# A change to a kernel

A Trainium2 kernel in raw Bass. Each change is traced through the code before it is run; then its result is given, and at the end why.

## The inputs

The reference program's inputs, by name, type and shape:

~~~text
L0_attn_a_x: float32 [1, 1024, 256]
L0_attn_a_wq: float32 [256, 16, 128]
L0_attn_a_wk: float32 [256, 16, 128]
L0_attn_a_wv: float32 [256, 16, 128]
L0_attn_a_wo: float32 [16, 128, 256]
L0_attn_a_q_scale: float32 [128]
L0_attn_a_k_scale: float32 [128]
L0_attn_b_w_attn: float32 [256, 768]
L0_attn_b_b_attn: float32 [768]
L0_attn_b_w_proj: float32 [256, 256]
L0_attn_b_b_proj: float32 [256]
L0_ffn_gate_w: float32 [16, 256]
L0_ffn_w1: float32 [16, 176, 256]
L0_ffn_w2: float32 [16, 256, 176]
L0_ffn_w3: float32 [16, 176, 256]
L0_ffn_sw1: float32 [352, 256]
L0_ffn_sw2: float32 [256, 352]
L0_ffn_sw3: float32 [352, 256]
~~~

## The kernel

This version passes the check below. Parts that the changes do not touch are left out, as marked.

~~~python
from contextlib import ExitStack
import numpy as np
import concourse.bass as bass
from concourse import mybir
F32 = mybir.dt.float32
F32R = mybir.dt.float32r
BF16 = mybir.dt.bfloat16
I32 = mybir.dt.int32
ALU = mybir.AluOpType
ACT = mybir.ActivationFunctionType
AX = mybir.AxisListType
ds = bass.ds
P = 128
N = 1024
E = 256
NT = N // P
NE = E // P
HA, DA = 16, 128
HB, DB = 16, 16
EXPERTS, INTER = 16, 176
# ... lines 21 to 27 left out
LN_EPS = 1e-5
RMS_EPS = 1e-6
MASKED = -1e30
ROUND = float(ROWS) * 2.0 ** 23
class Chain:
    def __init__(self, eng, sem):
        self.eng, self.sem, self.base, self.n = eng, sem, 0, 0
    def begin(self, base):
        self.base, self.n = base, 0
    def __call__(self, ins):
        ins.then_inc(self.sem, 1)
        self.n += 1
        self.eng.wait_ge(self.sem, self.base + self.n)
def after(eng, sem, value):
    if isinstance(value, int) and value <= 0:
        return
    eng.wait_ge(sem, value)
def own_slot(eng, met):
# ... lines 46 to 134 stand in the diff
        if gate is not None:
            self.key, self.shifted = mk.sb("key", [P, NT]), mk.sb("shifted", [P, NT, EXPERTS])
    def begin(self, m):
# ... lines 138 to 144 stand in the diff
        self.nc.gpsimd.memset(self.minus_half[:, :], -0.5).then_inc(self.half_set, 1)
        pool.wait_ge(self.half_set, 1)
    def variance(self, chain, u):
        for t in (2 * u, 2 * u + 1):
            last = self.nc.vector.bn_aggr(self.mv[:, t, :], self.m.stats[:, t, :])
        chain(last)
        two = slice(2 * u, 2 * u + 2)
        self.nc.vector.tensor_scalar(self.veps[:, two], self.mv[:, two, 1], LN_EPS, None, ALU.add)\
            .then_inc(self.var_ready, 1)
    def root(self, pool, u):
        pool.wait_ge(self.var_ready, u + 1)
        two = slice(2 * u, 2 * u + 2)
        self.nc.gpsimd.tensor_tensor(self.rstd[:, two], self.veps[:, two], self.minus_half[:, :], ALU.pow)\
            .then_inc(self.rstd_ready, 1)
    def even_row(self, dve, u):
        dve.wait_ge(self.rstd_ready, u + 1)
        t, two = 2 * u, slice(2 * u, 2 * u + 2)
        self.nc.vector.scalar_tensor_tensor(out=self.shift[:, two], in0=self.mv[:, two, 0], scalar=-1.0,
                                            in1=self.rstd[:, two], op0=ALU.mult, op1=ALU.mult)\
            .then_inc(self.shift_set, 1)
        self.nc.vector.tensor_scalar(self.xn[:, t, :], self.m.x[:, t, :], self.mv[:, t, 0:1],
                                     self.rstd[:, t:t + 1], ALU.subtract, ALU.mult).then_inc(self.even_set, 1)
    def odd_row(self, act, u):
        act.wait_ge(self.shift_set, u + 1)
        t = 2 * u + 1
        self.nc.scalar.activation(self.xn[:, t, :], self.m.x[:, t, :], ACT.Identity, bias=self.shift[:, t:t + 1],
                                  scale=self.rstd[:, t:t + 1]).then_inc(self.odd_set, 1)
    def turn(self, pe, u, bank):
        pe.wait_ge(self.even_set, u + 1)
        pe.wait_ge(self.odd_set, u + 1)
        for e in range(NE):
            for j in range(2):
                last = self.nc.tensor.transpose(bank[:, e, j * P:(j + 1) * P],
                                                self.xn[:, 2 * u + j, e * P:(e + 1) * P], self.m.ident[:, :])
        last.then_inc(self.turned, 1)
    def high(self, act, u, bank, plain):
        act.wait_ge(self.turned, u + 1)
        if plain:
            self.nc.scalar.activation(self.m.xnt[:, :, self.pair(u)], bank, ACT.Copy)
        self.nc.scalar.activation(self.m.xnt_hi[:, :, self.pair(u)], bank, ACT.Copy).then_inc(self.hi_set, 1)
# ... lines 185 to 191 stand in the diff
            for e in range(NE):
                last = self.nc.tensor.matmul(out[:, t * EXPERTS:(t + 1) * EXPERTS],
                                             self.m.xnt[:, e, t * P:(t + 1) * P], self.gate[:, e, :],
                                             start=e == 0, stop=e == NE - 1)
        last.then_inc(self.logits, 1)
    def less_max(self, dve, out):
        dve.wait_ge(self.logits, NT // 2)
        lg = out[:, 0:NT * EXPERTS].rearrange("p (t e) -> p t e", e=EXPERTS)
        self.nc.vector.tensor_reduce(self.key[:, :], lg, AX.X, ALU.max).then_inc(self.key_set, 1)
        dve.wait_ge(self.key_set, 1)
        self.nc.vector.tensor_tensor(self.shifted[:, :, :], lg,
                                     self.key[:, :].unsqueeze(2).broadcast_to([P, NT, EXPERTS]), ALU.subtract)
def three(nc, out, w_hi, w_lo, x_hi, x_lo, start, stop, **kw):
# ... lines 205 to 211 stand in the diff
    w_raw = [sb(f"w_raw{i}", [P, NE, C3]) for i in range(2)]
    w_hi = sb("w_hi", [P, NE, C3], F32R)
    w_lo = sb("w_lo", [P, NE, C3], F32R)
    wo_raw = sb("wo_raw", [P, HA, E])
# ... lines 216 to 224 left out
    def load_first(sp):
        sp.dma_start(w_raw[0][:, :, :], w_qkv[0]).then_inc(w_in[0], 16)
        sp.dma_start(w_raw[1][:, :, :], w_qkv[1]).then_inc(w_in[1], 16)
        sp.dma_start(scales[:, 0:1], q_scale).then_inc(const_in, 16)
        sp.dma_start(scales[:, 1:2], k_scale).then_inc(const_in, 16)
        sp.dma_start(wo_raw[:, :, :], w_o).then_inc(const_in, 16)
        for tile, src in ((m.rank[:, :], rank), (m.pieces[:, :], pieces), (m.dest[:, :, :], dest),
                          (spare_ids[:, :], spare)):
            sp.dma_start(tile, src).then_inc(const_in, 16)
    def first_high(act):
        act.wait_ge(w_in[0], 16)
        nc.scalar.activation(w_hi[:, :, :], w_raw[0][:, :, :], ACT.Copy).then_inc(first_hi, 1)
# ... lines 237 to 245 stand in the diff
    msq = sb("msq", [P, NT, 2])
    minus_half = sb("minus_half", [P, NT])
    rrms = sb("rrms", [P, NT, 2])
    qk_hi = [sb(f"qk_hi{i}", [P, 2, N], F32R) for i in range(2)]
# ... lines 250 to 260 left out
    s_ps = [ps(f"s_ps{i}", [P, N]) for i in range(2)]
# ... lines 262 to 264 left out
    half_set = sem("half_set")
# ... lines 266 to 289 left out
    chain_sem = sem("chain")
    xs_cleared, zeros_set = sem("xs_cleared"), sem("zeros_set")
    blank = m.xnt[:, :, :].rearrange("p e n -> p (e n)")[:, 0:4 * W].rearrange("p (k c) -> p k c", k=4)
# ... lines 293 to 300 left out
        head(HA - 1, 1, False)
    def last_bank(j):
        return s_ps[0] if j % 2 else mm_ps
    norm.begin(m.inner(scope, "an"))
# ... lines 305 to 315 stand in the diff
                for k in range(4):
                    dst = rows[k::4].rearrange("b p c -> p b c")
                    sp.dma_start(dst, blank[:, k:k + 1, :].broadcast_to([P, dst.shape[1], W]))\
                        .then_inc(xs_cleared, 16)
            with sp.Fori(1, PAIRS) as i:
                for c in range(2):
                    sp.wait_ge(w_split, i * 2 + (c - 1))
                    sp.dma_start(w_raw[c][:, :, :],
                                 w_qkv[ds(i * 2 + c, 1)].rearrange("a p e c -> (a p) e c")).then_inc(w_in[c], 16)
            sp.wait_ge(xs_cleared, 16 * 8)
        @block.gpsimd
        def _(pool):
            def split_w(h, c):
# ... lines 329 to 333 left out
                pool.wait_ge(pool_chain.sem, pool_chain.base + pool_chain.n)
                nc.gpsimd.tensor_tensor(w_lo[:, :, :], w_raw[c][:, :, :], f32(w_hi[:, :, :]),
                                        ALU.subtract).then_inc(w_split, 1)
            pool_chain = Chain(pool, half_set)
            def prep_batch(p, b):
                tiles = slice(4 * b, 4 * b + 4)
                pool.wait_ge(ms_ready, p * 2 + (b + 1))
                nc.gpsimd.tensor_tensor(rrms[:, tiles, :].rearrange("p t c -> p (t c)"),
                                        msq[:, tiles, :].rearrange("p t c -> p (t c)"),
                                        minus_half[:, :], ALU.pow).then_inc(rr_ready, 1)
                pool.wait_ge(rr_ready, p * 2 + (b + 1))
                qk = qkv[:, tiles, 0:2 * DA].rearrange("p t (c d) -> p t c d", d=DA)
                nc.gpsimd.tensor_tensor(qk, qk, rrms[:, tiles, :].unsqueeze(3).broadcast_to([P, 4, 2, DA]),
                                        ALU.mult).then_inc(qk_scaled, 1)
            def prep_v(p, c):
# ... lines 349 to 354 stand in the diff
            nc.gpsimd.memset(minus_half[:], -0.5).then_inc(half_set, 1)
            pool_chain.n = 1
            pool.wait_ge(half_set, 1)
            prep_batch(0, 0)
# ... lines 359 to 364 stand in the diff
                after(pool, op_mm, h * 4)
                own_slot(pool, met)
                nc.gpsimd.tensor_copy(wo_hi[:, :], wo_raw[:, ds(h, 1), :].rearrange("p a e -> p (a e)"))\
                    .then_inc(half_set, 1)
                pool_chain.n += 1
                pool.wait_ge(half_set, pool_chain.base + pool_chain.n)
                own_slot(pool, met)
                nc.gpsimd.tensor_tensor(wo_lo[:, :], wo_raw[:, ds(h, 1), :].rearrange("p a e -> p (a e)"),
                                        f32(wo_hi[:, :]), ALU.subtract).then_inc(wo_split, 1)
            def head(h, par, prep, i=None):
                first = isinstance(h, int) and h == 0
                pool_chain.begin(base + h * 2 - (0 if first else 1))
                if not first:
# ... lines 378 to 399 left out
        def _(act):
            def qkv_tile(p, i):
                act.wait_ge(qkv_mm, p * 8 + (i + 1))
                if i == 0:
                    after(act, qk_t, p * 4)
                    after(act, v_lo_out, p)
                nc.scalar.activation(qkv[:, i, :], bank_of(p, i)[:, 0:C3], ACT.Copy).then_inc(qkv_out, 1)
# ... lines 407 to 414 left out
            def v_out(p, c):
                act.wait_ge(qkv_out, p * 8 + 8)
                after(act, pv_mm, (p - 1) * 8)
                nc.scalar.activation(v_hi[c][:, :, :], qkv[:, :, 2 * DA:C3], ACT.Copy).then_inc(v_hi_out, 1)
# ... lines 419 to 426 left out
            def pt_out(g, t):
                J = t // 2
                for a in range(2):
# ... lines 430 to 432 left out
                    nc.scalar.activation(pt_hi[J % 2][:, 4 * a:4 * a + 4, (t % 2) * P:(t % 2 + 1) * P],
                                         t_ps[a][:, :, :], ACT.Copy).then_inc(p_hi_out, 1)
# ... lines 435 to 439 left out
            def head(h, par, prep):
                static = isinstance(h, int)
                for t in range(NT):
                    g = h * 8 + t
                    first = static and h == 0
                    if prep and t < 4:
                        qkv_tile(h + 1, 2 * t)
                    if not (first and t == 0):
# ... lines 448 to 452 left out
                    if prep and t < 4:
                        qkv_tile(h + 1, 2 * t + 1)
                    if t % 2 == 0 and not (first and t < 4):
                        j = (t // 2 + 2) % 4
                        o_out(h * 4 + (t // 2 - 2), j)
                    if prep and t in (3, 5):
# ... lines 459 to 467 stand in the diff
            exp_of(0, 0, 0, 0)
            each_head(act, head)
            pt_out(8 * HA - 1, NT - 1)
            o_out(4 * HA - 2, 2)
            o_out(4 * HA - 1, 3)
            norm.odd_row(act, 0)
            norm.odd_row(act, 1)
            norm.high(act, 0, turn_bank[0], True)
            norm.high(act, 1, turn_bank[1], True)
            norm.odd_row(act, 2)
            norm.high(act, 2, turn_bank[2], True)
            norm.odd_row(act, 3)
            norm.high(act, 3, turn_bank[3], True)
        @block.vector
        def _(dve):
            chain = Chain(dve, chain_sem)
# ... lines 484 to 491 left out
            def mean_squares(p, b):
                tiles = slice(4 * b, 4 * b + 4)
                nc.vector.tensor_scalar(msq[:, tiles, :], ssq[:, tiles, :], 1.0 / DA, RMS_EPS,
                                        ALU.mult, ALU.add).then_inc(ms_ready, 1)
            def qk_out(p, c, b):
                for r in range(2):
                    dve.wait_ge(qk_hi_out, p * 4 + (2 * b + r + 1))
                    cols = slice(512 * b, 512 * (b + 1))
                    nc.vector.scalar_tensor_tensor(
                        out=qk_lo[c][:, r, cols], in0=t_ps[r][:, :, :].rearrange("p a b -> p (a b)"),
                        scalar=scales[:, r:r + 1], in1=f32(qk_hi[c][:, r, cols]),
                        op0=ALU.mult, op1=ALU.subtract).then_inc(qk_lo_out, 1)
# ... lines 504 to 508 left out
            def pt_out(g, t):
                for a in range(2):
                    dve.wait_ge(p_hi_out, g * 2 + (a + 1))
                    where = (slice(None), slice(4 * a, 4 * a + 4), slice((t % 2) * P, (t % 2 + 1) * P))
                    nc.vector.tensor_tensor(pt_lo[t // 2 % 2][where], t_ps[a][:, :, :],
                                            f32(pt_hi[t // 2 % 2][where]), ALU.subtract).then_inc(p_lo_out, 1)
            def o_out(J, j):
                dve.wait_ge(o_hi_out, J + 1)
                cols = slice(2 * P * j, 2 * P * (j + 1))
                nc.vector.tensor_tensor(ot_lo[:, cols], pv_ps[:, 0:2 * P], f32(ot_hi[:, cols]),
                                        ALU.subtract).then_inc(o_lo_out, 1)
# ... lines 520 to 531 left out
            def head(h, par, prep):
                first = isinstance(h, int) and h == 0
                chain.begin(base + h * 16)
                for t in range(NT):
# ... lines 536 to 538 left out
                    if t >= 4 and not first:
# ... lines 540 to 542 left out
                    if not (first and t == 0):
                        pt_out(g - 1, (t - 1) % NT)
                    if t == 0 and not first:
                        invert(h - 1, 1 - par)
                    if prep and t < 4:
                        squares(h + 1, 2 * t + 1)
                        if t % 2:
                            mean_squares(h + 1, t // 2)
                    if t % 2 == 0 and not (first and t < 4):
# ... lines 552 to 557 stand in the diff
                    mean_squares(0, i // 4)
            for b in range(2):
                qk_out(0, 0, b)
            max_of(0, 0)
            base = chain.n
            each_head(dve, head)
            def statistics(j):
                dve.wait_ge(op_out, 4 * HA - 3 + j)
                for t in (2 * j, 2 * j + 1):
                    last = nc.vector.bn_stats(m.stats[:, t, :], m.x[:, t, :])
# ... lines 568 to 589 left out
        def _(pe):
            def qkv_tile(p, i):
                if i == 0:
                    pe.wait_ge(w_split, p + 1)
                    after(pe, op_out, (p - 2) * 4)
                    after(pe, qkv_out, p * 8)
                elif isinstance(p, int) and p == 0:
                    after(pe, qkv_out, i - 1)
                else:
                    pe.wait_ge(qkv_out, p * 8 + i)
                for e in range(NE):
                    rows = slice(i * P, (i + 1) * P)
                    last = three(nc, bank_of(p, i)[:, 0:C3], m.xnt_hi[:, e, rows], m.xnt_lo[:, e, rows],
                                 w_hi[:, e, :], w_lo[:, e, :], e == 0, e == NE - 1)
                last.then_inc(qkv_mm, 1)
# ... lines 605 to 615 left out
            def scores(g, t, c):
                after(pe, s_exp, g - 1)
                for half in range(2):
                    cols = slice(512 * half, 512 * (half + 1))
# ... lines 620 to 656 left out
            def head(h, par, prep):
                first = isinstance(h, int) and h == 0
                for t in range(NT):
# ... lines 660 to 671 left out
                    if not (first and t == 0):
# ... lines 673 to 676 left out
                    if not (first and t < 3):
                        s = t - 3
                        j = (s // 2) % 4
                        pv_head[0] = h if s >= 0 else h - 1
                        pv_half(h * 4 + s // 2, j, s % 2, par if s >= 0 else 1 - par)
                    if prep and t < 4:
# ... lines 683 to 690 stand in the diff
            scores(0, 0, 0)
            each_head(pe, head)
            transpose_p(8 * HA - 1, NT - 1, None)
            pv_head[0] = HA - 1
# ... lines 695 to 702 left out
            norm.turn(pe, 0, turn_bank[0])
# ... lines 704 to 710 left out
def mixture(nc, scope, tag, m, w13, w2a, w2b, shared, rows0, norm, front=None, more=(), store=None):
    more = dict(more)
    mk = m.inner(scope, tag)
    sb, ps, sem = mk.sb, mk.ps, mk.sem
# ... lines 715 to 731 left out
    xn = rows_sb[0][:, :, 0:E]
    x_ps = [ps("x_ps0", [P, 512])]
    G = [P, NT, EXPERTS]
# ... lines 735 to 780 left out
    x_out, stored, chain_sem = sem("x_out"), sem("stored"), sem("chain")
# ... lines 782 to 799 left out
    with nc.Block() as block:
# ... lines 801 to 870 left out
        def _(act):
            nc.scalar.activation(rows_sb[1][:, :, 0:E], xn, ACT.Copy).then_inc(rows_copied, 1)
# ... lines 873 to 877 left out
            def shared_high(t):
                act.wait_ge(h_t, t + 1)
                after(act, y_mm, t - 1)
                nc.scalar.activation(ht_hi[t % 2][:, :, :].rearrange("p a b -> p (a b)"), h_ps[0][:, 0:3 * P],
                                     ACT.Copy).then_inc(h_hi_out, 1)
# ... lines 883 to 904 left out
            def y_of(b, c):
# ... lines 906 to 909 left out
                nc.scalar.activation(y_b[c][:, :], y_ps[c][:, 0:E], ACT.Copy).then_inc(b_y_out, 1)
# ... lines 911 to 913 left out
            def first_weights(b, c):
# ... lines 915 to 918 left out
                nc.scalar.activation(w13_b[c % 2][:, 0, :, :].rearrange("p k c -> p (k c)"),
                                     w13_sb[:, ds(e, 1), :, :].rearrange("p a k c -> p (a k c)"),
                                     ACT.Copy).then_inc(first_w13, 1)
# ... lines 922 to 957 left out
        def _(dve):
            chain = Chain(dve, chain_sem)
            V = nc.vector
            rank = m.rank[:, :].unsqueeze(1).broadcast_to(G)
# ... lines 962 to 972 left out
            V.tensor_tensor(chosen[:, :, :], pick[:, 0], pick[:, 1], ALU.add).then_inc(chosen_set, 1)
# ... lines 974 to 999 left out
            def set_weights():
# ... lines 1001 to 1007 left out
                V.tensor_tensor(top[:, :, :], picked[:, :, :], rtotal[:, :].unsqueeze(1).broadcast_to([P, 2, NT]),
                                ALU.mult).then_inc(tops_set, 1)
            def shared_hidden(t):
# ... lines 1011 to 1014 left out
                V.tensor_tensor(hidden[q][:, 0:F], gated[q][:, :], up_ps[q][1][:, 0:F], ALU.mult).then_inc(h_out, 1)
            def shared_low(t):
                q = t % 2
                dve.wait_ge(h_hi_out, t + 1)
                V.tensor_tensor(ht_lo[q][:, :, :].rearrange("p a b -> p (a b)"), h_ps[0][:, 0:3 * P],
                                f32(ht_hi[q][:, :, :]).rearrange("p a b -> p (a b)"),
                                ALU.subtract).then_inc(h_lo_out, 1)
            def shared_add(t):
                dve.wait_ge(y_mm, t + 1)
                V.tensor_tensor(m.x[:, t, :], m.x[:, t, :], y_ps[t % 2][:, 0:E], ALU.add).then_inc(y_out, 1)
# ... lines 1025 to 1114 left out
        def _(pe):
# ... lines 1116 to 1162 left out
            def x_t(b, c):
                pe.wait_ge(xg_in[c], 16 * (b // 4) + 16 if isinstance(b, int) else (b - c) * 4 + 16)
                after(pe, b_xt_out, b - 1)
                for e in range(NE):
                    cols = slice(e * P, (e + 1) * P)
# ... lines 1168 to 1181 left out
            def h_tr(b, c):
# ... lines 1183 to 1185 left out
                for k in range(2):
                    cols = slice(k * P, (k + 1) * P)
# ... lines 1188 to 1238 left out
def attention_b(nc, scope, m, w, b_values, w_proj, b_proj, o_sb, wp_hi, wp_lo):
    mk = m.inner(scope, "b")
    GH, GROUPS, VW, VS = 4, 4, 32, DB + 1
    HALF, C = NT // 2, N // 2
    KM, KS = 3 * DB, 3 * DB + 2
    wp_raw, out_bias = mk.sb("wp_raw", [P, NE, E]), mk.sb("out_bias", [P, E])
    with ExitStack() as inner:
# ... lines 1246 to 1295 left out
        FIRST = lead[0]
# ... lines 1297 to 1299 left out
        for k, (_, c) in enumerate(TASKS):
# ... lines 1301 to 1320 left out
        turn = [("max", i) for i in range(FIRST)]
# ... lines 1322 to 1325 left out
        before = {u: turn[n - 3] if n >= 3 else None for n, u in enumerate(turn)}
# ... lines 1327 to 1348 left out
        least, high, parts_set = ak.sem("least"), ak.sem("high"), ak.sem("parts_set")
# ... lines 1350 to 1359 left out
        with nc.Block() as block:
            @block.sync
            def _(sp):
                sp.dma_start(v_bias[:, :], b_values.broadcast_to([P, E])).then_inc(vb_in, 16)
                sp.wait_ge(ones_set, 1)
                for r in range(2):
                    sp.dma_start(f32(kst[64 * r + KM:64 * r + KS, :, :]),
                                 two_ones[:, :].unsqueeze(1).broadcast_to([2, HB // 2, N])).then_inc(ones_in, 16)
                def first_keys(half, landed):
                    cols = slice(half * C, (half + 1) * C)
                    sp.wait_ge(qk_hi_out, 2 * half + 2)
                    for p in range(2):
                        for r in range(2):
                            for k in range(2):
                                row_move(sp, p, r, kst, k, f32(k_hi[0]), cols, landed[p])
                def pair(p):
                    c = p // 4
                    sp.wait_ge(qk_lo_out, 4 * c + 4)
                    for r in range(2):
                        for k, piece in enumerate((f32(q_hi[c]), q_lo[c], f32(q_hi[c]))):
                            row_move(sp, p, r, qst, k, piece, slice(0, N), pair_in[p])
                        for k, piece in enumerate((f32(k_hi[c]), f32(k_hi[c]), k_lo[c])):
                            row_move(sp, p, r, kst, k, piece, slice(0, N), pair_in[p])
                first_keys(0, early_in)
                first_keys(1, pair_in)
                for p in range(2, HB // 2):
                    pair(p)
                sp.dma_start(wp_raw[:, :, :], w_proj).then_inc(wp_in, 16)
                sp.dma_start(out_bias[:, :], b_proj.broadcast_to([P, E])).then_inc(wp_in, 16)
            @block.gpsimd
            def _(pool):
# ... lines 1391 to 1403 left out
                def cut(s):
                    pool.wait_ge(st_exp, s + 1)
                    where = heads_of(s, slice(0, P)).rearrange("p r i w -> p (i r) w")
                    nc.gpsimd.affine_select(out=where, in_=where, compare_op=ALU.is_ge, fill=0.0, base=0,
                                            pattern=[[0, where.shape[1]], [1, P]], channel_multiplier=-1)\
                        .then_inc(st_cut, 1)
                def first_lows(half, landed):
                    cols = slice(half * C, (half + 1) * C)
# ... lines 1412 to 1445 left out
            def _(act):
                def first_queries(half, landed):
                    cols = slice(half * C, (half + 1) * C)
# ... lines 1449 to 1453 left out
                for n in range(8):
                    hi, _, col, half = chunks[n]
# ... lines 1456 to 1491 left out
            def _(dve):
                for n in range(8):
                    hi, lo, col, half = chunks[n]
                    cols = slice(half * C, (half + 1) * C)
# ... lines 1496 to 1499 left out
                def max_of(i):
# ... lines 1501 to 1507 left out
                    if TASKS[k][1] and i == END[k] - 1:
                        dve.wait_ge(max_out, END[k])
                        low, other = (neg[:, k, j].rearrange("p t i r -> p t (i r)") for j in range(2))
# ... lines 1511 to 1545 left out
            def _(pe):
                def project(n):
                    after(pe, qk_lo_out, n - 5)
                    _, _, col, half = chunks[n]
                    cols, ch = slice(half * C, (half + 1) * C), slice(col * P, (col + 1) * P)
# ... lines 1551 to 1561 left out
                def slot_free(unit):
                    was = before[unit]
                    if was is None:
                        pe.wait_ge(qk_lo_out, 4 + 2 * turn.index(unit))
# ... lines 1566 to 1672 left out
def out_projection(nc, m, o_sb, wp_hi, wp_lo, norm, load_weights, zero_rows, load_rest):
    with ExitStack() as inner:
# ... lines 1675 to 1681 left out
        chain_sem = ok.sem("chain")
        norm.begin(ok.inner(inner, "bon"))
        with nc.Block() as block:
            @block.sync
            def _(sp):
                load_weights(sp)
                load_rest(sp)
            @block.gpsimd
            def _(pool):
                norm.halves(pool)
                zero_rows(pool)
                for u in range(4):
                    norm.root(pool, u)
            @block.scalar
            def _(act):
                for u in range(4):
                    act.wait_ge(o_t, u + 1)
                    nc.scalar.activation(ot_hi[:, :, 2 * P * u:2 * P * (u + 1)], o_ps[u][:, :, :], ACT.Copy)\
                        .then_inc(hi_out, 1)
                for u in range(4):
                    norm.odd_row(act, u)
                    norm.high(act, u, o_ps[u][:, :, :], True)
            @block.vector
            def _(dve):
                chain = Chain(dve, chain_sem)
                def low(u):
                    dve.wait_ge(hi_out, u + 1)
                    cols = slice(2 * P * u, 2 * P * (u + 1))
                    nc.vector.tensor_tensor(ot_lo[:, :, cols], o_ps[u][:, :, :], f32(ot_hi[:, :, cols]),
                                            ALU.subtract).then_inc(lo_out, 1)
                def add(t):
                    dve.wait_ge(y_mm, t + 1)
                    nc.vector.tensor_tensor(m.x[:, t, :], m.x[:, t, :], y_ps[t % 2][:, 0:E], ALU.add).then_inc(y_out, 1)
# ... lines 1715 to 1735 left out
            def _(pe):
                def turn(u):
                    for e in range(NE):
                        for j in range(2):
                            last = nc.tensor.transpose(o_ps[u][:, e, j * P:(j + 1) * P],
                                                       o_sb[:, 2 * u + j, e * P:(e + 1) * P], m.ident[:, :])
                    last.then_inc(o_t, 1)
# ... lines 1743 to 1762 left out
class SharedExpert:
    def __init__(self, m):
        self.hi13, self.lo13 = m.sb("s13_hi", [P, NE, 2 * F], F32R), m.sb("s13_lo", [P, NE, 2 * F], F32R)
        self.gate = m.sb("gate", [P, NE, EXPERTS])
        self.hi2, self.lo2 = m.sb("s2_hi", [P, 3, E], F32R), m.sb("s2_lo", [P, 3, E], F32R)
    def steps(self, nc, m, gate, s13, s2a, s2b):
        raw13, raw2 = m.sb("s13_raw", [P, NE, 2 * F]), m.sb("s2_raw", [P, 3, E])
        loaded, hi_set, lo_set = m.sem("s_loaded"), m.sem("s_hi_set"), m.sem("s_lo_set")
        parts = [(raw13[:, :, :], self.hi13[:, :, :], self.lo13[:, :, :]),
                 (raw2[:, 0:2, :], self.hi2[:, 0:2, :], self.lo2[:, 0:2, :]),
                 (raw2[0:F3, 2, :], self.hi2[0:F3, 2, :], self.lo2[0:F3, 2, :])]
        def load(sp):
            for (raw, _, _), src in zip(parts, (s13, s2a, s2b)):
                sp.dma_start(raw, src).then_inc(loaded, 16)
            sp.dma_start(self.gate[:, :, :], gate).then_inc(loaded, 16)
        def split(pool):
            pool.wait_ge(loaded, 64)
            for raw, hi, _ in parts:
                nc.gpsimd.tensor_copy(hi, raw).then_inc(hi_set, 1)
            pool.wait_ge(hi_set, 3)
            for raw, hi, lo in parts:
                nc.gpsimd.tensor_tensor(lo, raw, f32(hi), ALU.subtract).then_inc(lo_set, 1)
        return {"sync": load, "pool": split}
class AttentionWeights:
    def __init__(self, m):
        self.hi, self.lo = m.sb("hi", [P, NE, 3 * E], F32R), m.sb("lo", [P, NE, 3 * E], F32R)
        self.bias = m.sb("bias", [P, 4])
    def steps(self, nc, m, w_attn, b_cols, rope, rope_cols):
        raw, raw_bias = m.sb("raw", [P, NE, 3 * E]), m.sb("raw_bias", [P, 2, 4])
        turn_cols, bias_sin = m.sb("turn_cols", [P, 2, 4]), m.sb("bias_sin", [P, 4])
        turn = m.sb("turn", [P, 2, E])
# ... lines 1794 to 1796 left out
        hi_set, lo_set = m.sem("hi_set"), m.sem("lo_set")
        def load(sp):
# ... lines 1799 to 1801 left out
            sp.dma_start(turn[:, :, :], rope.broadcast_to([P, 2, E])).then_inc(loaded, 16)
        def rotate(pool):
# ... lines 1804 to 1821 left out
            nc.gpsimd.tensor_tensor(self.bias[:, :], self.bias[:, :], bias_sin[:, :], ALU.add).then_inc(rotated, 1)
        def high(act):
            act.wait_ge(rotated, 1)
            nc.scalar.activation(self.hi[:, :, :], raw[:, :, :], ACT.Copy).then_inc(hi_set, 1)
        def low(dve):
            dve.wait_ge(hi_set, 1)
            nc.vector.tensor_tensor(self.lo[:, :, :], raw[:, :, :], f32(self.hi[:, :, :]), ALU.subtract)\
                .then_inc(lo_set, 1)
        return {"sync": load, "pool": rotate, "scalar": high, "vector": low}
class Memory:
    def __init__(self, nc, scope, tag):
        self.nc, self.scope, self.tag = nc, scope, tag
    def inner(self, scope, tag):
        return Memory(self.nc, scope, tag)
    def sb(self, name, shape, dt=F32):
        return self.scope.enter_context(self.nc.sbuf_tensor(f"{self.tag}_{name}", shape, dt))
    def ps(self, name, shape, dt=F32):
        return self.scope.enter_context(self.nc.psum_tensor(f"{self.tag}_{name}", shape, dt))
    def sem(self, name):
        return self.nc.alloc_semaphore(f"{self.tag}_{name}")
def program(nc, x, w_qkv, w_o, q_scale, k_scale, w_attn, b_cols, b_values, rope, rope_cols, w_proj, b_proj, gate, w13, w2a, w2b,
            s13, s2a, s2b, rank, pieces, dest, spare, out):
    with ExitStack() as ctx:
        m = Memory(nc, ctx, "m")
        m.x = m.sb("x", [P, NT, E])
        m.stats = m.sb("stats", [P, NT, 6])
        m.xnt = m.sb("xnt", [P, NE, N])
        m.rows = m.sb("rows", [P, NT * W])
        rows0 = m.rows[:, :].rearrange("p (t c) -> p t c", c=W)
        m.xnt_hi = m.sb("xnt_hi", [P, NE, N], F32R)
        m.xnt_lo = m.sb("xnt_lo", [P, NE, N], F32R)
        m.ident = m.sb("ident", [P, P])
        m.ident_bf = m.sb("ident_bf", [P, P], BF16)
        m.mask = m.sb("mask", [P, P], BF16)
        m.ident_sh = m.sb("ident_sh", [P, P], BF16)
        m.mask_sh = m.sb("mask_sh", [P, P], BF16)
        m.before = m.sb("before", [P, P], BF16)
        m.ones_bf = m.sb("ones_bf", [P, P], BF16)
        m.rank = m.sb("rank", [P, EXPERTS])
        m.pieces = m.sb("pieces", [1, PIECES])
        m.dest = m.sb("dest", [P, 2, NT], I32)
        m.xs = {tag: nc.dram_tensor(f"sorted_rows_{tag}", (BLOCKS, P, W), F32, kind="Internal").ap()
                for tag in ("moe1", "moe3")}
        m.ys = nc.dram_tensor("results", (2 * N + 4 * P, E), F32, kind="Internal").ap()
# ... lines 1866 to 1904 stand in the diff
                mixture(nc, scope, "moe1", m, w13, w2a, w2b, shared, rows0, norm,
                        more=weights_b.steps(nc, m.inner(scope, "wb"), w_attn, b_cols, rope, rope_cols))
            ob = m.inner(until_out, "ob")
            o_parts = [ob.sb("o_sb", [P, NT, E]), ob.sb("wp_hi", [P, NE, E], F32R), ob.sb("wp_lo", [P, NE, E], F32R)]
            with nc.cleanup_on_exit(), ExitStack() as scope:
                attention_b(nc, scope, m, weights_b, b_values, w_proj, b_proj, *o_parts)
            with ExitStack() as scope:
                def front(*weights):
                    out_projection(nc, m, *o_parts, norm, *weights)
                mixture(nc, scope, "moe3", m, w13, w2a, w2b, shared, rows0, norm, front=front, store=out)
# ... lines 1915 to 1920 left out
def kernel(**inputs):
# ... lines 1922 to 1932 left out
    s13 = np.concatenate([part("L0_ffn_sw1"), part("L0_ffn_sw3")])
# ... lines 1934 to 1938 left out
    arrays = {
# ... lines 1940 to 1951 left out
        "gate": tiles(part("L0_ffn_gate_w").T),
# ... lines 1953 to 1955 left out
        "s13": tiles(s13.T),
        "s2a": tiles(s2[0:2 * P]),
        "s2b": np.ascontiguousarray(s2[2 * P:F]),
        "rank": np.tile(EXPERTS - np.arange(EXPERTS, dtype=np.float32), (P, 1)),
# ... lines 1960 to 1970 left out
~~~

## The check

Each version is built for the chip and then run in the instruction-level simulator with its race detector on. The run must end, and the outputs must be finite and agree with the reference within bounds. A version can fail by a data race, a semaphore race, a deadlock, NaN or inf, wrong values, a read of memory that it has not written, or a refusal by the build. The simulator fills memory that was never written with NaN and refuses most reads of bytes that still belong to an earlier tile.

## Change 1, to the kernel above

~~~diff
--- before.py
+++ after.py
@@ -46,89 +46,13 @@
     eng.sem_inc(met, 1)
 def f32(ap):
     return ap.bitcast(F32)
-def layer_norm(nc, scope, tag, m, xn=None, x_in=None, split_f32=False, per_pair=None, more=()):
-    more = dict(more)
-    mk = m.inner(scope, tag)
-    mv = mk.sb("mv", [P, NT, 2])
-    veps = mk.sb("veps", [P, NT])
-    minus_half = mk.sb("minus_half", [P, NT])
-    rstd = mk.sb("rstd", [P, NT])
-    xn = mk.sb("xn", [P, NT, E]) if xn is None else xn
-    xps = [mk.ps(f"xps{u}", [P, 2, 2 * P]) for u in range(NT // 2)]
-    half_set = mk.sem("half_set")
-    var_ready = mk.sem("var_ready")
-    rstd_ready = mk.sem("rstd_ready")
-    xn_ready = mk.sem("xn_ready")
-    transposed = mk.sem("transposed")
-    hi_ready = mk.sem("hi_ready")
-    lo_ready = mk.sem("lo_ready")
-    chain_sem = mk.sem("chain")
-    with nc.Block() as block:
-        if "sync" in more:
-            @block.sync
-            def _(sp):
-                more["sync"](sp)
-        @block.gpsimd
-        def _(pool):
-            nc.gpsimd.memset(minus_half[:], -0.5).then_inc(half_set, 1)
-            pool.wait_ge(half_set, 1)
-            pool.wait_ge(var_ready, 1)
-            nc.gpsimd.tensor_tensor(rstd[:], veps[:], minus_half[:], ALU.pow).then_inc(rstd_ready, 1)
-            if "pool" in more:
-                more["pool"](pool)
-        @block.vector
-        def _(dve):
-            chain = Chain(dve, chain_sem)
-            if x_in is not None:
-                for t in range(NT):
-                    dve.wait_ge(x_in[t // 2], 16)
-                    last = nc.vector.bn_stats(m.stats[:, t, :], m.x[:, t, :])
-                chain(last)
-            for t in range(NT):
-                last = nc.vector.bn_aggr(mv[:, t, :], m.stats[:, t, :])
-            chain(last)
-            nc.vector.tensor_scalar(veps[:], mv[:, :, 1], LN_EPS, None, ALU.add).then_inc(var_ready, 1)
-            dve.wait_ge(rstd_ready, 1)
-            for t in range(NT):
-                nc.vector.tensor_scalar(xn[:, t, :], m.x[:, t, :], mv[:, t, 0:1], rstd[:, t:t + 1],
-                                        ALU.subtract, ALU.mult).then_inc(xn_ready, 1)
-            for u in range(NT // 2):
-                dve.wait_ge(hi_ready, u + 1)
-                cols = slice(2 * P * u, 2 * P * (u + 1))
-                nc.vector.tensor_tensor(m.xnt_lo[:, :, cols], xps[u][:, :, :], f32(m.xnt_hi[:, :, cols]),
-                                        ALU.subtract).then_inc(lo_ready, 1)
-            if "vector" in more:
-                more["vector"](dve)
-        @block.tensor
-        def _(pe):
-            for u in range(NT // 2):
-                pe.wait_ge(xn_ready, 2 * u + 2)
-                for e in range(NE):
-                    for j in range(2):
-                        last = nc.tensor.transpose(xps[u][:, e, j * P:(j + 1) * P],
-                                                   xn[:, 2 * u + j, e * P:(e + 1) * P], m.ident[:, :])
-                last.then_inc(transposed, 1)
-                if per_pair is not None and u > 0:
-                    pe.wait_ge(hi_ready, u)
-                    per_pair(u - 1)
-            if per_pair is not None:
-                pe.wait_ge(hi_ready, NT // 2)
-                per_pair(NT // 2 - 1)
-        @block.scalar
-        def _(act):
-            if "scalar_first" in more:
-                more["scalar_first"](act)
-            for u in range(NT // 2):
-                act.wait_ge(transposed, u + 1)
-                cols = slice(2 * P * u, 2 * P * (u + 1))
-                if split_f32:
-                    nc.scalar.activation(m.xnt[:, :, cols], xps[u][:, :, :], ACT.Copy)
-                nc.scalar.activation(m.xnt_hi[:, :, cols], xps[u][:, :, :], ACT.Copy).then_inc(hi_ready, 1)
-            if "scalar" in more:
-                more["scalar"](act)
 class Norm:
-    def __init__(self, nc, m, mk, xn, gate=None):
+    def __init__(self, nc, m, mk, xn, gate=None, like=None):
         self.nc, self.m, self.xn, self.gate = nc, m, xn, gate
+        if like is not None:
+            self.mv, self.veps, self.rstd, self.shift = like.mv, like.veps, like.rstd, like.shift
+            self.minus_half = like.minus_half
+            return
         self.mv, self.veps = mk.sb("mv", [P, NT, 2]), mk.sb("veps", [P, NT])
         self.rstd, self.shift = mk.sb("rstd", [P, NT]), mk.sb("shift", [P, NT])
         self.minus_half = mk.sb("minus_half", [P, 2])
@@ -138,7 +62,7 @@
         self.half_set, self.var_ready, self.rstd_ready = m.sem("half_set"), m.sem("var_ready"), m.sem("rstd_ready")
         self.shift_set, self.even_set, self.odd_set = m.sem("shift_set"), m.sem("even_set"), m.sem("odd_set")
         self.turned, self.hi_set, self.logits = m.sem("turned"), m.sem("hi_set"), m.sem("logits")
-        self.key_set = m.sem("key_set")
+        self.key_set, self.lo_set = m.sem("key_set"), m.sem("lo_set")
     def pair(self, u):
         return slice(2 * P * u, 2 * P * (u + 1))
     def halves(self, pool):
@@ -185,7 +109,7 @@
     def low(self, dve, u, bank):
         dve.wait_ge(self.hi_set, u + 1)
         self.nc.vector.tensor_tensor(self.m.xnt_lo[:, :, self.pair(u)], bank, f32(self.m.xnt_hi[:, :, self.pair(u)]),
-                                     ALU.subtract)
+                                     ALU.subtract).then_inc(self.lo_set, 1)
     def gates(self, pe, u, out):
         pe.wait_ge(self.hi_set, u + 1)
         for t in (2 * u, 2 * u + 1):
@@ -205,7 +129,7 @@
     nc.tensor.matmul(out, w_hi, x_hi, start=start, stop=False, **kw)
     nc.tensor.matmul(out, w_hi, x_lo, start=False, stop=False, **kw)
     return nc.tensor.matmul(out, w_lo, x_hi, start=False, stop=stop, **kw)
-def attention_a(nc, scope, m, x_in, w_qkv, w_o, q_scale, k_scale, rank, pieces, dest, spare, more, norm):
+def attention_a(nc, scope, m, x_in, w_qkv, w_o, q_scale, k_scale, rank, pieces, dest, spare, more, norm, constants, load_x, made):
     mk = m.inner(scope, "a")
     sb, ps, sem = mk.sb, mk.ps, mk.sem
     C3 = 3 * DA
@@ -237,9 +161,8 @@
     def first_low(pool):
         pool.wait_ge(first_hi, 1)
         nc.gpsimd.tensor_tensor(w_lo[:, :, :], w_raw[0][:, :, :], f32(w_hi[:, :, :]), ALU.subtract).then_inc(w_split, 1)
-    with ExitStack() as inner:
-        layer_norm(nc, inner, "ln0", m, x_in=x_in,
-                   more={"sync": load_first, "scalar_first": first_high, "pool": first_low})
+    first = Norm(nc, m, None, norm.xn, like=norm)
+    first.begin(m.inner(scope, "a0"))
     qkv = sb("qkv", [P, NT, C3])
     junk = sb("junk", [P, DA])
     ssq = sb("ssq", [P, NT, 2])
@@ -305,11 +228,14 @@
     turn_bank = [s_ps[1][:, 512 * i:512 * (i + 1)].rearrange("p (e n) -> p e n", e=NE) for i in range(2)] + \
         [t_ps[i][:, :, :].rearrange("p (e j) n -> p e (j n)", e=NE) for i in range(2)]
     gate_bank = s_ps[0][:, 512:1024]
+    first_bank = [s_ps[i // 2][:, 512 * (i % 2):512 * (i % 2 + 1)].rearrange("p (e n) -> p e n", e=NE) for i in range(4)]
     def bank_of(p, i):
         return pv_ps if isinstance(p, int) and p == 0 and i % 2 else mm_ps
     with nc.Block() as block:
         @block.sync
         def _(sp):
+            load_x(sp)
+            load_first(sp)
             more["sync"](sp)
             sp.wait_ge(zeros_set, 1)
             for rows in m.xs.values():
@@ -349,6 +275,13 @@
                 pool.wait_ge(v_hi_out, p + 1)
                 nc.gpsimd.tensor_tensor(v_lo[c][:, :, :], qkv[:, :, 2 * DA:C3], f32(v_hi[c][:, :, :]),
                                         ALU.subtract).then_inc(v_lo_out, 1)
+            constants[0](pool)
+            first.halves(pool)
+            first.root(pool, 0)
+            first.root(pool, 1)
+            first_low(pool)
+            first.root(pool, 2)
+            first.root(pool, 3)
             nc.gpsimd.memset(blank[:, :, 0:E], 0.0)
             pool.wait_ge(const_in, const_loads * 16)
             nc.gpsimd.tensor_copy(blank[:, :, E:W].bitcast(I32), spare_ids[:, :].unsqueeze(2)).then_inc(zeros_set, 1)
@@ -359,6 +292,7 @@
             prep_batch(0, 1)
             split_w(1, 1)
             prep_v(0, 0)
+            constants[1](pool)
             pool.wait_ge(const_in, const_loads * 16)
             base = pool_chain.n
             def split_wo(h):
@@ -459,9 +393,16 @@
                         qk_out(h + 1, 1 - par, (t - 3) // 2)
                     if prep and t == 4:
                         v_out(h + 1, 1 - par)
+            first_high(act)
+            first.odd_row(act, 0)
+            first.high(act, 0, first_bank[0], False)
+            for u in range(4):
+                if u < 3:
+                    first.odd_row(act, u + 1)
+                    first.high(act, u + 1, first_bank[u + 1], False)
+                qkv_tile(0, 2 * u)
+                qkv_tile(0, 2 * u + 1)
             act.wait_ge(const_in, const_loads * 16)
-            for i in range(NT):
-                qkv_tile(0, i)
             for b in range(2):
                 qk_out(0, 0, b)
             v_out(0, 0)
@@ -552,6 +493,19 @@
                         o_out(h * 4 + (t // 2 - 2), (t // 2 + 2) % 4)
                     if prep and t in (3, 5):
                         qk_out(h + 1, 1 - par, (t - 3) // 2)
+            for u in range(4):
+                dve.wait_ge(x_in[u], 16)
+                for t in (2 * u, 2 * u + 1):
+                    last = nc.vector.bn_stats(m.stats[:, t, :], m.x[:, t, :])
+                chain(last)
+                first.variance(chain, u)
+                if u:
+                    first.even_row(dve, u - 1)
+                if u > 1:
+                    first.low(dve, u - 2, first_bank[u - 2])
+            first.even_row(dve, 3)
+            first.low(dve, 2, first_bank[2])
+            first.low(dve, 3, first_bank[3])
             for i in range(NT):
                 squares(0, i)
                 if i % 4 == 3:
@@ -683,8 +637,16 @@
                         qkv_tile(h + 1, 2 * t + 1)
                     if prep and t in (3, 5):
                         qk_batch(h + 1, (t - 3) // 2, g - 1)
-            for i in range(NT):
-                qkv_tile(0, i)
+            pe.wait_ge(made, 2)
+            for u in range(4):
+                first.turn(pe, u, first_bank[u])
+                if u:
+                    pe.wait_ge(first.lo_set, u)
+                    qkv_tile(0, 2 * u - 2)
+                    qkv_tile(0, 2 * u - 1)
+            pe.wait_ge(first.lo_set, 4)
+            qkv_tile(0, 6)
+            qkv_tile(0, 7)
             for b in range(2):
                 qk_batch(0, b, None)
             pe.wait_ge(qk_lo_out, 4)
@@ -1866,39 +1828,41 @@
         shared = SharedExpert(m)
         made = m.sem("made")
         x_in = [m.sem(f"x_in{u}") for u in range(NT // 2)]
-        with nc.Block() as block:
-            @block.sync
-            def _(sp):
-                for u in range(NT // 2):
-                    sp.dma_start(m.x[:, 2 * u:2 * u + 2, :], x[:, 2 * u:2 * u + 2, :]).then_inc(x_in[u], 16)
-            @block.gpsimd
-            def _(pool):
-                nc.gpsimd.memset(m.ident[:, :], 0.0).then_inc(made, 1)
-                nc.gpsimd.memset(m.ident_bf[:, :], 0.0).then_inc(made, 1)
-                nc.gpsimd.memset(m.mask[:, :], 0.0).then_inc(made, 1)
-                nc.gpsimd.memset(m.ident_sh[:, :], 0.0).then_inc(made, 1)
-                nc.gpsimd.memset(m.mask_sh[:, :], 0.0).then_inc(made, 1)
-                nc.gpsimd.memset(m.before[:, :], 1.0).then_inc(made, 1)
-                nc.gpsimd.memset(m.ones_bf[:, :], 1.0).then_inc(made, 1)
-                pool.wait_ge(made, 7)
-                for eye in (m.ident, m.ident_bf):
-                    nc.gpsimd.affine_select(out=eye[:, :], in_=eye[:, :], compare_op=ALU.not_equal, fill=1.0,
-                                            base=0, pattern=[[-1, P]], channel_multiplier=1).then_inc(made, 1)
-                nc.gpsimd.affine_select(out=m.mask[:, :], in_=m.mask[:, :], compare_op=ALU.is_ge, fill=MASKED,
-                                        base=0, pattern=[[-1, P]], channel_multiplier=1).then_inc(made, 1)
-                nc.gpsimd.affine_select(out=m.before[:, :], in_=m.before[:, :], compare_op=ALU.is_gt, fill=0.0,
-                                        base=0, pattern=[[1, P]], channel_multiplier=-1).then_inc(made, 1)
-                pool.wait_ge(made, 11)
-                for half, base in ((slice(0, 64), 64), (slice(64, P), 0)):
-                    nc.gpsimd.affine_select(out=m.mask_sh[half, :], in_=m.mask_sh[half, :], compare_op=ALU.is_ge,
-                                            fill=MASKED, base=base, pattern=[[-1, P]], channel_multiplier=1)
-                    nc.gpsimd.affine_select(out=m.ident_sh[half, :], in_=m.ident_sh[half, :],
-                                            compare_op=ALU.not_equal, fill=1.0, base=base, pattern=[[-1, P]],
-                                            channel_multiplier=1)
+        def load_x(sp):
+            for u in range(NT // 2):
+                sp.dma_start(m.x[:, 2 * u:2 * u + 2, :], x[:, 2 * u:2 * u + 2, :]).then_inc(x_in[u], 16)
+        def constants(pool):
+            nc.gpsimd.memset(m.ident[:, :], 0.0).then_inc(made, 1)
+            pool.wait_ge(made, 1)
+            nc.gpsimd.affine_select(out=m.ident[:, :], in_=m.ident[:, :], compare_op=ALU.not_equal, fill=1.0,
+                                    base=0, pattern=[[-1, P]], channel_multiplier=1).then_inc(made, 1)
+        def late_constants(pool):
+            nc.gpsimd.memset(m.ident_bf[:, :], 0.0).then_inc(made, 1)
+            nc.gpsimd.memset(m.mask[:, :], 0.0).then_inc(made, 1)
+            nc.gpsimd.memset(m.ident_sh[:, :], 0.0).then_inc(made, 1)
+            nc.gpsimd.memset(m.mask_sh[:, :], 0.0).then_inc(made, 1)
+            nc.gpsimd.memset(m.before[:, :], 1.0).then_inc(made, 1)
+            nc.gpsimd.memset(m.ones_bf[:, :], 1.0).then_inc(made, 1)
+            pool.wait_ge(made, 8)
+            nc.gpsimd.affine_select(out=m.ident_bf[:, :], in_=m.ident_bf[:, :], compare_op=ALU.not_equal, fill=1.0,
+                                    base=0, pattern=[[-1, P]], channel_multiplier=1).then_inc(made, 1)
+            nc.gpsimd.affine_select(out=m.mask[:, :], in_=m.mask[:, :], compare_op=ALU.is_ge, fill=MASKED,
+                                    base=0, pattern=[[-1, P]], channel_multiplier=1).then_inc(made, 1)
+            nc.gpsimd.affine_select(out=m.before[:, :], in_=m.before[:, :], compare_op=ALU.is_gt, fill=0.0,
+                                    base=0, pattern=[[1, P]], channel_multiplier=-1).then_inc(made, 1)
+            pool.wait_ge(made, 11)
+            for half, base in ((slice(0, 64), 64), (slice(64, P), 0)):
+                nc.gpsimd.affine_select(out=m.mask_sh[half, :], in_=m.mask_sh[half, :], compare_op=ALU.is_ge,
+                                        fill=MASKED, base=base, pattern=[[-1, P]], channel_multiplier=1)                    .then_inc(made, 1)
+                nc.gpsimd.affine_select(out=m.ident_sh[half, :], in_=m.ident_sh[half, :],
+                                        compare_op=ALU.not_equal, fill=1.0, base=base, pattern=[[-1, P]],
+                                        channel_multiplier=1).then_inc(made, 1)
+            pool.wait_ge(made, 15)
         norm = Norm(nc, m, m.inner(ctx, "norm"), rows0[:, :, 0:E], shared.gate)
         with nc.cleanup_on_exit(), ExitStack() as scope:
             attention_a(nc, scope, m, x_in, w_qkv, w_o, q_scale, k_scale, rank, pieces, dest, spare,
-                        more=shared.steps(nc, m.inner(scope, "sh"), gate, s13, s2a, s2b), norm=norm)
+                        more=shared.steps(nc, m.inner(scope, "sh"), gate, s13, s2a, s2b), norm=norm,
+                        constants=(constants, late_constants), load_x=load_x, made=made)
         with ExitStack() as until_out:
             weights_b = AttentionWeights(m.inner(until_out, "wb"))
             with nc.cleanup_on_exit(), ExitStack() as scope:
~~~

### Trace

1. The hunks in order.
   - `layer_norm` goes; `Norm.__init__` gains `like`, sharing `mv, veps, rstd, shift, minus_half`.
   - `begin` adds `lo_set`; `low` increments it.
   - `attention_a` takes `constants, load_x, made`. The inner LN block becomes `first = Norm(..., like=norm)` with semaphores under tag `a0`.
   - `first_bank` makes four one-bank views of `s_ps[0..1]`.
   - SP gains `load_x` and `load_first`.
   - Pool gains `constants[0]`, `first.halves`, four roots, `first_low` and later `constants[1]`.
   - ACT interleaves `odd_row`/`high` with `qkv_tile(0, ·)`, and its `const_in` wait moves after them.
   - DVE gains statistics, variance, `even_row` and `low`.
   - PE gains `made >= 2`, turns, `lo_set` waits and tiles.
   - `program` drops the first Block and splits the constants in two.

2. Names. With `like`, `__init__` returns before `key`/`shifted`; `gate` is None and neither `gates` nor `less_max` is called on `first`. `mk` is None but is not touched before the return. `begin` supplies every semaphore that `halves`, `variance`, `root`, `even_row`, `odd_row`, `turn`, `high` and `low` use. Does the local `first = isinstance(...)` shadow the object? It is assigned inside each `head`, so the engine bodies still see the outer object.

3. Space. No SBUF tensor is added; the LN's own were released at `ExitStack` exit before `qkv` was allocated. `first_bank[i]` is 512 fp32 columns, which is 2048 bytes, one bank, viewed as [P, 2, 256]. That matches `xnt_hi[:, :, pair(u)]`. Banks used: `s_ps` 4; the `xps` set of 4 is gone.

4. Deadlock, first trips.
   - SP issues x, then weights, with no wait.
   - DVE u=0: `x_in[0] >= 16`, stats, variance gives `var_ready` 1. u=1: variance gives 2, then `even_row(0)` waits `rstd_ready >= 1`.
   - Pool: `made` 1, affine 2, `halves`, root(0), root(1). The latter needs `var_ready >= 2`, already issued before `even_row(0)`. Then `first_low` needs `first_hi`.
   - ACT opens with `first_high`, needing only `w_in[0]`. Then `odd_row(0)` needs `shift_set` 1, and `high(0)` needs `turned` 1.
   - PE `turn(0)` needs `made` 2, `even_set` 1, `odd_set` 1.
   No cycle so far.

5. Middle trips.
   - DVE u=2: variance(2), `even_row(1)`, then `low(0)` waiting `hi_set >= 1`. Could that block root(2)? `var_ready` 3 is raised before it, and `hi_set` 1 depends on nothing later.
   - ACT `odd_row(1)` needs `shift_set` 2, given by `even_row(1)` before `low(0)`; PE `turn(1)` follows.
   - PE waits `lo_set >= 1`, then tile 0 with `w_split >= 1` from `first_low`, then tile 1 with `qkv_out >= 0`, which is no wait.
   - ACT runs `high(1)`, then copies tiles 0 and 1. PE `turn(2)` needs `shift_set` 3 through `odd_row(2)`, which ACT issues after those copies. `even_row(2)` is in DVE u=3, ahead of `low(1)`, and root(2) precedes it on Pool.
   - PE tiles 2 and 3 need `lo_set` 2, and `qkv_out` 1 and 2. Satisfied.

6. Last trips. DVE after the loop issues `even_row(3)`, `low(2)`, `low(3)`. ACT u=2 does `odd_row(3)`, `high(3)`, tiles 4 and 5. PE u=3 does `turn(3)`, then `lo_set >= 3`, then tiles 4 and 5 with `qkv_out` 3 and 4. `turn(3)` precedes tile 4 on PE, and ACT takes `high(3)` before tile 4, so both orders agree. Tiles 6 and 7 follow `lo_set >= 4`. The chain ends.

7. PSUM. Bank u is written by PE, read by ACT after `turned >= u+1`, then by DVE after `hi_set >= u+1`: never two engines at once. The Trainium skill's PSUM page calls any two engines on one bank and quadrant a collision; here the next writer of `s_ps` is `scores(0, 0, 0)`, issued on PE after `pe.wait_ge(first.lo_set, 4)`. Tiles alternate `mm_ps` and `pv_ps`; PE tile i waits until copy i-2 is done (`qkv_out` i-1), so the two banks are not shared.

8. Semaphore `made`. PE waits 2 while the late memsets add 3 to 8. Can a late increment stand in for the affine's? `prep_v(0, 0)` waits `v_hi_out >= 1`, which follows `qkv_out >= 8`, hence PE tiles, hence PE's passage of `made >= 2`. So late increments come after that wait. Late counts: 2+6=8, +3=11, +4=15, matching the three waits. The Pool reads its own memset bytes behind those waits.

9. Removed barrier. Readers of constants from the old blocks:
   - `scales`: ACT waits `const_in` before `qk_out`, and DVE's `qk_out` follows `qk_hi_out`.
   - `wo_raw`, `spare_ids`: Pool waits `const_in`.
   - `w_raw[0]`: refilled at i=1, c=0 after `w_split >= 1`, which follows `first_low` and, through `first_hi`, `first_high`.
   - `ident`: `made >= 2`.
   Are `ident_bf` and `mask` read by this block's PE before they are written? Score and probability code is partly left out. The printed parts cover all 1024 columns and all eight key blocks with no mask, and no printed line of this block names these tiles; later blocks follow the block end.

10. Shared buffers. `norm` later rewrites `stats, mv, veps, rstd, shift, minus_half, rows`. `first`'s ACT reads of `rstd`/`shift` precede `odd_set`, `turned`, `hi_set`, then `v_hi_out`, which Pool waits on, and DVE waits `hi_set` itself. `xn` reads by PE end with `turned`. The Pool memset of `blank` lies in `m.xnt`, which `high(..., False)` leaves alone.

11. DVE chain. `variance` and the stats add two counts per u, 8 in all, to `chain_sem`. `base = chain.n` is taken afterwards and `chain.begin(base + h * 16)` moves along with it. `bn_stats` and `bn_aggr` pairs wait on the last of two, on one FIFO engine. The tail's chain calls are left out. Pool's `half_set` chain is a separate semaphore from `a0_half_set`, so `pool_chain.n = 1` still holds.

12. Operands. Pool touches only SBUF; `first_low` is the same instruction as before; PE transposes write fp32 banks. `x_in` waits are 16 per own semaphore, one DMA each.

13. Weighing. Every new wait has an earlier source on an acyclic path, and each bank has one owner at a time. The riskiest new access is PE's reuse of `s_ps` for scores after DVE's last `low`, closed by `pe.wait_ge(first.lo_set, 4)`. Remaining risk sits in the unseen lines that may read a late constant. The forecast is that it passes.

Verdict before the run: it passes the check (chance of passing: 82 in 100).

### Result

The version passed the check. It also gave the right result on a Trainium2 chip.

## Why change 1 passed

A near version failed with a data race:

~~~text
RaceCondition: Serialization hazard (Pool instruction with Q7 core 4 reading SBUF partitions 64-79 then Pool instruction with Q7 core 0 reading SBUF partitions 64-79): the earlier instruction is Pool instruction #32 and engine Pool is only synchronized with Pool instructions through #29 when the current instruction issues; two Q7 cores both reading, or both writing, the same 16 SBUF partitions at the same time can corrupt data and hang the Pool engine (seen on trn2 hardware). Make the Pool engine wait for the earlier instruction's completion before it issues the current one.
Earlier instruction:
[cut]
~~~

From that version to this one:

~~~diff
--- before.py
+++ after.py
@@ -1846,15 +1846,17 @@
             pool.wait_ge(made, 8)
             nc.gpsimd.affine_select(out=m.ident_bf[:, :], in_=m.ident_bf[:, :], compare_op=ALU.not_equal, fill=1.0,
-                                    base=0, pattern=[[-1, P]], channel_multiplier=1)
+                                    base=0, pattern=[[-1, P]], channel_multiplier=1).then_inc(made, 1)
             nc.gpsimd.affine_select(out=m.mask[:, :], in_=m.mask[:, :], compare_op=ALU.is_ge, fill=MASKED,
-                                    base=0, pattern=[[-1, P]], channel_multiplier=1)
+                                    base=0, pattern=[[-1, P]], channel_multiplier=1).then_inc(made, 1)
             nc.gpsimd.affine_select(out=m.before[:, :], in_=m.before[:, :], compare_op=ALU.is_gt, fill=0.0,
-                                    base=0, pattern=[[1, P]], channel_multiplier=-1)
+                                    base=0, pattern=[[1, P]], channel_multiplier=-1).then_inc(made, 1)
+            pool.wait_ge(made, 11)
             for half, base in ((slice(0, 64), 64), (slice(64, P), 0)):
                 nc.gpsimd.affine_select(out=m.mask_sh[half, :], in_=m.mask_sh[half, :], compare_op=ALU.is_ge,
-                                        fill=MASKED, base=base, pattern=[[-1, P]], channel_multiplier=1)
+                                        fill=MASKED, base=base, pattern=[[-1, P]], channel_multiplier=1)                    .then_inc(made, 1)
                 nc.gpsimd.affine_select(out=m.ident_sh[half, :], in_=m.ident_sh[half, :],
                                         compare_op=ALU.not_equal, fill=1.0, base=base, pattern=[[-1, P]],
-                                        channel_multiplier=1)
+                                        channel_multiplier=1).then_inc(made, 1)
+            pool.wait_ge(made, 15)
         norm = Norm(nc, m, m.inner(ctx, "norm"), rows0[:, :, 0:E], shared.gate)
         with nc.cleanup_on_exit(), ExitStack() as scope:
~~~

The weak place is `late_constants`. Its three full-height selects start at partition 0, so core 4 handles partitions 64 to 79. The loop's second half starts at 64, so core 0 handles 64 to 79. By the message, two cores both reading, or both writing, the same 16 partitions at once are a hazard unless Pool waits for the earlier instruction. The message puts core 0 on partitions 64 to 79, so the cores are counted from the operand's start partition.

This version raises `made` in each full-height select, 8 + 3 = 11, and `pool.wait_ge(made, 11)` stands before the loop. The near version lacks those increments and that wait. Its message says Pool was synchronized only through #29, and the earlier instruction is #32. Likely #29 is the last memset covered by `made >= 8`, #32 the `m.before` select, and the later one the `slice(64, P)` select on `m.mask_sh`. The original kernel had the same protection: 7 memsets plus 4 selects, then `pool.wait_ge(made, 11)`.

The loop's two halves use disjoint partitions. Its four selects bring `made` to 15, and `pool.wait_ge(made, 15)` guards the Pool work that now follows in the same block. No run of a version without only that last wait is shown.

The trace in hindsight. The `made` wait at 11, which step 8 counted, decided the outcome. Step 8 counted 8, 11 and 15 correctly but tied them only to memset bytes. It did not ask about a Pool instruction starting at partition 64, so the reason for the waits at 11 and 15 went unstated, and step 13 named the `s_ps` reuse as the riskiest access instead.

Step 7's next writer of `s_ps` and step 9's lack of early readers of `ident_bf` and `mask` rested partly on left-out lines. The pass in the checker settles both doubts there. The chip's right result is a separate observation.

To carry over. When Pool constant code is split or moved, check for a completion wait between Pool instructions whose operands start at different partitions yet cover the same ones, both before the shifted instruction and after it.
